# A change to a kernel

A Trainium2 kernel in raw Bass for eight cores. Each change is traced through the code before it is run; then its result is given, and at the end why.

## The inputs

From the reference program:

~~~python
kernel_name = 'mk_seq_preln_d1_jaxref_2048_41bc7e'
def setup_inputs(seed: int = 0):
    np.random.seed(seed)
    _w = jnp.asarray
    def _L0_attn_setup():
        import jax, jax.numpy as jnp
        import numpy as np
        B, S, DIM = (2, 2048, 2048)
        H, HD = (16, 128)
        WIN = 512
        ROPE_BASE = 10000.0
        INIT_STD = 0.02
        def _rope(x, cos, sin):
            x1 = x[..., 0::2]
            x2 = x[..., 1::2]
            c = cos[None, None]
            s = sin[None, None]
            r1 = x1 * c - x2 * s
            r2 = x1 * s + x2 * c
            return jnp.stack([r1, r2], axis=-1).reshape(x.shape)
        key = jax.random.key(seed)
        ks = jax.random.split(key, 5)
        x = jax.random.normal(ks[0], (B, S, DIM), dtype=jnp.float32)
        Wq = jax.random.normal(ks[1], (DIM, DIM), dtype=jnp.float32) * INIT_STD
        Wk = jax.random.normal(ks[2], (DIM, DIM), dtype=jnp.float32) * INIT_STD
        Wv = jax.random.normal(ks[3], (DIM, DIM), dtype=jnp.float32) * INIT_STD
        Wo = jax.random.normal(ks[4], (DIM, DIM), dtype=jnp.float32) * INIT_STD
        return {'x': x, 'Wq': Wq, 'Wk': Wk, 'Wv': Wv, 'Wo': Wo}
    _L0_attn_in = _L0_attn_setup()
    def _L0_ffn_setup():
        import jax, jax.numpy as jnp
        import numpy as np
        key = jax.random.key(seed)
        k1, k2, k3, k4, k5 = jax.random.split(key, 5)
        B, L, H, N = (2, 2048, 2048, 8192)
        x = jax.random.normal(k1, (B, L, H), dtype=jnp.float32)
        W0 = jax.random.normal(k2, (N, H), dtype=jnp.float32) * (1.0 / np.sqrt(H))
        bias0 = jax.random.normal(k3, (N,), dtype=jnp.float32) * 0.02
        W1 = jax.random.normal(k4, (H, N), dtype=jnp.float32) * (1.0 / np.sqrt(N))
        bias1 = jax.random.normal(k5, (H,), dtype=jnp.float32) * 0.02
        return {'x': x, 'W0': W0, 'bias0': bias0, 'W1': W1, 'bias1': bias1}
    _L0_ffn_in = _L0_ffn_setup()
    _d = {
        "L0_attn_x": _L0_attn_in["x"],
        "L0_attn_Wq": _L0_attn_in["Wq"],
        "L0_attn_Wk": _L0_attn_in["Wk"],
        "L0_attn_Wv": _L0_attn_in["Wv"],
        "L0_attn_Wo": _L0_attn_in["Wo"],
        "L0_ffn_W0": _L0_ffn_in["W0"],
        "L0_ffn_bias0": _L0_ffn_in["bias0"],
        "L0_ffn_W1": _L0_ffn_in["W1"],
        "L0_ffn_bias1": _L0_ffn_in["bias1"],
    }
    _x0 = _d["L0_attn_x"]
    _d["L0_attn_x"] = jax.random.normal(jax.random.fold_in(jax.random.key(seed), 1), (2, 8192, 2048), dtype=_x0.dtype)
    del _x0
    return _d
~~~

## The kernel

This version passes the check below. Parts that the changes do not touch are left out, as marked.

~~~python
import numpy as np
import ml_dtypes
from contextlib import ExitStack
import concourse.bass as bass
import concourse.mybir as mybir
from concourse.bass_utils import run_bass_kernel_spmd
F32 = mybir.dt.float32
BF16 = mybir.dt.bfloat16
U16 = mybir.dt.uint16
AF = mybir.ActivationFunctionType
OP = mybir.AluOpType
BF = ml_dtypes.bfloat16
B, S, D, H, HD, WIN = 2, 8192, 2048, 16, 128, 512
TOWN = 2048
CTX = TOWN + WIN
DFF = 8192
SCALE = float(HD) ** -0.5
NEGM = -1.0e9
EPS = 1e-5
NU = 8
NT1 = CTX // 128
NT2 = TOWN // 128
NPROJ = 28 * NU
NITEM = NPROJ + 4 * NT2
NSTEP = 32 * NU
NGRP = NSTEP // 4
WR1 = 8
WR2 = 5
NKC, NVC, NQC = 6, 6, 4
KB = 1024
def proj_items():
    items = []
    for u in range(NU):
        for b in range(5):
            items += [("K", u, b, 0), ("K", u, b, 1), ("V", u, b, 0), ("V", u, b, 1)]
            if b:
                items += [("Q", u, b, 0), ("Q", u, b, 1)]
    for t in range(NT2):
        items += [("Y", t, fc, 0) for fc in range(4)]
    return items
ITEMS = proj_items()
ITEM_AT = {it: k for k, it in enumerate(ITEMS)}
LAST_OF_BLOCK = {(u, b): max(k for k, it in enumerate(ITEMS[:NPROJ]) if it[1:3] == (u, b))
                 for u in range(NU) for b in range(5)}
ROPES = [k for k, it in enumerate(ITEMS) if it[0] in "KQ"]
ROPE_NO = {k: r for r, k in enumerate(ROPES)}
VS = [k for k, it in enumerate(ITEMS) if it[0] == "V"]
V_NO = {k: r for r, k in enumerate(VS)}
DREL = [k for k, it in enumerate(ITEMS) if it[0] != "V"]
DREL_NO = {k: r for r, k in enumerate(DREL)}
def step_of(i):
    u, r = divmod(i, 32)
    qb, r = divmod(r, 8)
    hh, qc = divmod(r, 4)
    return u, qb, hh, qc
def last_step(u, qb):
    return (u * 4 + qb) * 8 + 7
def step_slot(i):
    u, r = divmod(i, 32)
    if u == 0:
        pos = 23 + r * 23 / 32
    elif u == 1:
        pos = 46 + r * 6 / 8
    else:
        pos = 28 * u + 14 + r * 7 / 8
    return int(4 * pos)
def ln_slot(t):
    b, j = divmod(t, 4)
    return (2, 6, 10, 13)[j] if b == 1 else 16 + 24 * (b - 2) + 6 * j + 1
def plan():
    at = {}
    for i in range(NSTEP):
        h = step_slot(i)
        assert h not in at
        at[h] = i
    for d in range(4):
        at[step_slot(NSTEP - 1) + 4 * (d + 1)] = NSTEP + d
    lns = {ln_slot(t): t for t in range(4, NT1)}
    lds = {ln_slot(t) + 2: t for t in range(4, NT1)}
    ev = [("X", t) for t in range(4)]
    ev += [("LS", 0), ("LC", 0), ("X", 4), ("TB", 0), ("LS", 1), ("LT", 0), ("LC", 1), ("X", 5),
           ("LS", 2), ("LT", 1), ("LD", 0), ("LC", 2), ("X", 6), ("LS", 3), ("LT", 2), ("LD", 1),
           ("LC", 3), ("X", 7), ("LT", 3), ("LD", 2), ("LD", 3),
           ("LS", 4), ("LC", 4), ("X", 8), ("TB", 1), ("LS", 5)]
    blocks = {4 * LAST_OF_BLOCK[(u, b)] + 4: 5 * u + b for u in range(NU) for b in range(5)}
    turn = {}
    outs = {}
    lnr = {4 * (NPROJ + 4 * t + 4) + 1: t for t in range(NT2 - 1)}
    lnp = {4 * (NPROJ + 4 * t + 4) + 2 * j + 2: (t, j) for t in range(NT2 - 1) for j in range(4)}
    lt2 = []
    for h in range(4 * NITEM):
        k, q = divmod(h, 4)
        i = at.get(h)
        if q == 0 and k:
            ev.append(("RA", k - 1))
        if h in lds:
            ev.append(("LD", lds[h]))
        if i is not None:
            if i >= 7 and (i - 7) % 4 == 0:
                ev.append(("M", (i - 7) // 4))
            if i < NSTEP:
                ev.append(("S", i))
            if 1 <= i <= NSTEP:
                ev.append(("E", i - 1))
        if q == 0 and k >= 2 and ITEMS[k - 2][0] in "KQ":
            ev.append(("RD", k - 2))
        if q == 0 and k and ITEMS[k - 1][0] == "Y":
            ev.append(("RD", k - 1))
            if ITEMS[k - 1][2] == 3:
                ev.append(("LA", ITEMS[k - 1][1]))
        if i is not None:
            if 2 <= i <= NSTEP + 1:
                ev.append(("N", i - 2))
            if 3 <= i <= NSTEP + 2:
                turn[h + 1] = i - 3
            if i >= 7 and (i - 7) % 4 == 0:
                outs[h + 1] = (i - 7) // 4
        if h in lns:
            t = lns[h]
            ev.append(("LT", t))
            if t + 1 < NT1:
                ev.append(("LC", t + 1))
            if t + 2 < NT1:
                ev.append(("LS", t + 2))
            if t + 5 < NT1:
                ev.append(("X", t + 5))
            if t + 1 == NT1 - 1:
                ev.append(("MSK", 0))
        if h in blocks and blocks[h] + 2 < 5 * NU:
            ev.append(("TB", blocks[h] + 2))
        ev.append(("P", k, q))
        if h in turn:
            ev.append(("T", turn[h]))
        if h in outs:
            ev.append(("O", outs[h]))
        if h in lnr:
            ev.append(("LR", lnr[h]))
        if h in lnp:
            ev.append(("LP",) + lnp[h])
        if ITEMS[k][0] == "Y" and q == 3:
            w = k - NPROJ
            if w % 4 == 1 and w >= 5:
                lt2.append(("T2", (w - 5) // 4, 0))
            if w % 4 == 2 and w >= 6:
                lt2.append(("T2", (w - 6) // 4, 1))
        if lt2 and h not in turn and h - 1 not in turn:
            ev.append(lt2.pop(0))
    ev += lt2
    ev += [("RD", NITEM - 1), ("LA", NT2 - 1)] + [("LR", NT2 - 1)] + [("LP", NT2 - 1, j) for j in range(4)]
    ev += [("F1", 0, 0), ("T2", NT2 - 1, 0),
           ("F1", 0, 1), ("T2", NT2 - 1, 1)]
    ev += [("F1", 0, n) for n in range(2, 64)]
    ev += [("F2", 0, fc) for fc in range(4)]
    ev += [("F1", 1, n) for n in range(64)]
    ev += [("F2", 1, fc) for fc in range(4)]
    return ev
PLAN = plan()
T_USE = {}
for _e in PLAN:
    if _e[0] in ("T", "T2"):
        T_USE[_e] = len(T_USE)
def evicted(k):
    if ITEMS[k][0] == "V":
        return "sVev", V_NO[k] + 1
    return "sDrel", DREL_NO[k] + 1
def f2_order():
    order = [(t, n) for t in range(8) for n in range(8)]
    order += [(t, n) for n in range(8, 56) for t in range(8)]
    order += [(t, n) for t in range(8) for n in range(56, 64)]
    return order
F2_ORDER = f2_order()
def f2_piece_end(fc_no, q):
    if q >= 14:
        return "sF2", 8 * fc_no + 8
    return "sW1", 13 * fc_no + max(q, 1)
def ring2(j):
    half, r = divmod(j, 128)
    if r < 64:
        return half, "w0", r, 0
    return half, "w1", (r - 64) // 16, (r - 64) % 16
def ring2_end(j):
    half, kind, a, q = ring2(j)
    if kind == "w0":
        return "sF1", 64 * half + a + 1
    return f2_piece_end(4 * half + a, q)
def build_nc():
    nc = bass.Bass("TRN2", target_bir_lowering=False, dynamic_dma_scratch_size=16384)
    def dram_in(name, shape, dtype=F32):
        return nc.dram_tensor(name, shape, dtype, kind="ExternalInput").ap()
# ... lines 190 to 200 left out
    o_sp = nc.dram_tensor("o_sp", [4, 128, 8192], BF16, kind="Internal").ap()
    y_sp = nc.dram_tensor("y_sp", [TOWN, D], F32, kind="Internal").ap()
    l2_sp = nc.dram_tensor("l2_sp", [2, 128, 8, 2048], BF16, kind="Internal").ap()
    out = nc.dram_tensor("out", [TOWN, D], F32, kind="ExternalOutput").ap()
    base = (nc.sbuf_base + 63) // 64 * 64
    def sb(name, cols, dtype, kb):
        return nc.alloc_sbuf_tensor_at(name, [128, cols], dtype, offset=base + int(kb * KB))
    ln1T = [sb(f"ln1T{b}", 8192, BF16, 16 * b) for b in range(5)]
    wr = [sb(f"wr{j}", 2048, BF16, 80 + 4 * j) for j in range(WR1)]
# ... lines 210 to 235 left out
    idm = sb("idm_s", 128, BF16, 204)
# ... lines 237 to 248 left out
    with ctx:
        e = ctx.enter_context
        psA = e(nc.psum_tensor("psA", [128, 1024], F32))
        psB = e(nc.psum_tensor("psB", [128, 1024], F32))
        psS = e(nc.psum_tensor("psS", [128, 1024], F32))
        psTO = e(nc.psum_tensor("psTO", [128, 1024], F32))
        wide = [psA, psB, psS, psTO]
        psS16 = psS.bitcast(BF16)
        psT16 = psTO.bitcast(BF16)
        def bank(n):
            return wide[n // 2][:, (n % 2) * 512:(n % 2) * 512 + 512]
        names = (["sIdm", "sEps", "sB0", "sMsk", "sHal", "sHm", "sSt", "sAl", "sLn", "sLT", "sLda", "sLdb",
# ... lines 261 to 263 left out
                 + [f"sX{j}" for j in range(4)] + [f"sTab{j}" for j in range(2)]
                 + [f"sWr{j}" for j in range(WR1)] + [f"sWf{j}" for j in range(WR2)]
                 + [f"sWo{j}" for j in range(4)] + [f"sOst{j}" for j in range(2)]
                 + [f"sOT{j}" for j in range(2)] + [f"sXy{j}" for j in range(3)]
                 + [f"sYst{j}" for j in range(3)] + [f"sL2s{j}" for j in range(2)]
                 + [f"sYb{j}" for j in range(8)] + [f"sOut{j}" for j in range(8)])
        sem = {n: e(nc.semaphore(n)) for n in names}
        def chunk_end(u, b):
            return last_step(u, min(b, 3))
        with nc.Block() as blk:
            @blk.gpsimd
            def _(p):
                for j in range(6 * NU):
                    u, r = divmod(j, 6)
                    if 1 <= j <= 7:
                        p.wait_ge(sem["sSt"], (2, 3, 3, 5, 6, 14, 14)[j - 1])
                    if j >= WR1:
                        uo, ro = divmod(j - WR1, 6)
                        kind = ("K", "K", "V", "V", "Q", "Q")[ro]
                        which = (0, 1, 1, 1, 0, 1)[ro]
                        p.wait_ge(sem["sP"], ITEM_AT[(kind, uo, 4, which)] + 1)
                    p.dma_start(wr[j % WR1][:], wqkv[j, :, :]).then_inc(sem[f"sWr{j % WR1}"], 16)
                for fc in range(4):
                    p.wait_ge(sem["sP"], LAST_OF_BLOCK[(NU - 1, fc)] + 1)
                    for q in range(4):
                        p.dma_start(wo[fc][:, q * 2048:(q + 1) * 2048],
                                    wo_r[4 * fc + q, :, :]).then_inc(sem[f"sWo{fc}"], 16)
                p.wait_ge(sem["sO"], NGRP)
                for j in range(256):
                    half, kind, a, q = ring2(j)
                    if j < WR2:
                        p.wait_ge(sem["sP"], NPROJ + 24 + 8 * j)
                    else:
                        name, value = ring2_end(j - WR2)
                        p.wait_ge(sem[name], value)
                    src = w0_r[a, :, :] if kind == "w0" else w1_r[16 * a + q, :, :]
                    p.dma_start(wf[j % WR2][:], src).then_inc(sem[f"sWf{j % WR2}"], 16)
            @blk.sync
            def _(s):
                s.dma_start(idm[:], idm_in).then_inc(sem["sIdm"], 16)
                yload = [0]
                def ost_done(grp):
                    for j in range(2):
                        n = (grp - j) // 2 + 1
                        if n > 0:
                            s.wait_ge(sem[f"sOst{j}"], 16 * n)
                def load_yb(ei):
                    half, r = divmod(ei, 32)
                    fc, t = divmod(r, 8)
                    if ei >= 8:
                        s.wait_ge(sem[f"sOut{t}"], 16 * (ei // 8))
                    row = (half * 8 + t) * 128
                    s.dma_start(yb[t][:], y_sp[row:row + 128, fc * 512:(fc + 1) * 512]
                                ).then_inc(sem[f"sYb{t}"], 16)
                for ev in PLAN:
                    if ev[0] == "X":
                        t = ev[1]
                        if t >= 4:
                            s.wait_ge(sem["sLn"], t - 3)
                        s.dma_start(xb[t % 4][:], x_ctx[t * 128:(t + 1) * 128, :]
                                    ).then_inc(sem[f"sX{t % 4}"], 16)
                    elif ev[0] == "TB":
                        n = ev[1]
                        if n >= 2:
                            uo, bo = divmod(n - 2, 5)
                            lastk = max(k for k in ROPES if k <= LAST_OF_BLOCK[(uo, bo)])
                            s.wait_ge(sem["sKQ"], ROPE_NO[lastk] + 1)
                        s.dma_start(tab[n % 2][:], tab_in[n % 5, :, :]
                                    ).then_inc(sem[f"sTab{n % 2}"], 16)
                    elif ev[0] == "MSK":
                        s.wait_ge(sem["sLn"], NT1 - 1)
                        s.dma_start(msk[:], msk_in).then_inc(sem["sMsk"], 16)
                        s.dma_start(hal[:], hal_in).then_inc(sem["sHal"], 16)
# ... lines 337 to 348 left out
                    elif ev[0] == "P" and ev[2] == 0:
                        k = ev[1]
                        w = k - NPROJ
                        if w == -4:
                            s.wait_ge(sem["sP"], LAST_OF_BLOCK[(NU - 2, 4)] + 1)
                            s.dma_start(yt[0][:], x_ctx[WIN:WIN + 128, :]
                                        ).then_inc(sem["sXy0"], 16)
                        if w == -2:
                            s.wait_ge(sem["sP"], ITEM_AT[("K", NU - 1, 4, 1)] + 1)
                            s.dma_start(yt[1][:], x_ctx[WIN + 128:WIN + 256, :]
                                        ).then_inc(sem["sXy1"], 16)
                        if w == 1:
                            s.wait_ge(sem["sP"], NPROJ)
                            s.dma_start(yt[2][:], x_ctx[WIN + 256:WIN + 384, :]
                                        ).then_inc(sem["sXy2"], 16)
# ... lines 364 to 366 left out
                        if w == 18:
                            ost_done(4 * (8 * (NU - 1)) // 4 + 5)
                            s.wait_ge(sem["sP"], NPROJ + 16)
                            s.dma_start(oT[0][:], o_sp[2, :, :]).then_inc(sem["sOT0"], 16)
                        if w == 34:
                            ost_done(NGRP - 1)
                            s.wait_ge(sem["sP"], NPROJ + 32)
                            s.dma_start(oT[1][:], o_sp[3, :, :]).then_inc(sem["sOT1"], 16)
                        if w == 46:
# ... lines 376 to 397 left out
                    elif ev[0] == "F1":
                        if ev[1:] == (0, 60):
                            s.wait_ge(sem["sTc"], len(T_USE))
                            for j in range(3):
                                s.wait_ge(sem[f"sYst{j}"], 16 * ((NT2 - 1 - j) // 3 + 1))
# ... lines 403 to 418 left out
                        if 4 * half + fc < 7:
                            for t in range(8):
                                load_yb(32 * half + 8 * fc + 8 + t)
                for t in range(8):
                    s.wait_ge(sem[f"sOut{t}"], 16 * 8)
            @blk.tensor
            def _(tn):
                tn.wait_ge(sem["sIdm"], 16)
                for ev in PLAN:
                    if ev[0] == "LT":
                        t = ev[1]
                        tn.wait_ge(sem["sLn"], t + 1)
                        if t >= 2:
                            tn.wait_ge(sem["sLda"], t - 1)
                        if t >= 4:
                            tn.wait_ge(sem["sLdb"], t - 3)
                        pt = (psS16, psT16)[t % 2]
                        for ic in range(16):
                            ins = tn.transpose(pt[:, ic * 128:(ic + 1) * 128],
                                               lnb[t % 2][:, ic * 128:(ic + 1) * 128], idm[:])
                        ins.then_inc(sem["sLT"], 1)
                    elif ev[0] == "P":
                        k, q = ev[1:]
                        kind, u, b, x = ITEMS[k]
                        pb = bank(k % 4)
                        if q == 0:
                            if k >= 4:
                                name, value = evicted(k - 4)
                                tn.wait_ge(sem[name], value)
                            if kind in "KVQ":
                                if u == 0 and kind == "K" and x == 0:
                                    tn.wait_ge(sem["sLda"], 4 * (b + 1))
                                    tn.wait_ge(sem["sLdb"], 4 * b + 2)
                                if (kind == "K" and b == 0) or (kind == "Q" and b == 1):
                                    j = 6 * u + x + (4 if kind == "Q" else 0)
                                    tn.wait_ge(sem[f"sWr{j % WR1}"], 16 * (j // WR1 + 1))
                                if kind == "V" and b == 0 and x == 0:
                                    for j in (6 * u + 2, 6 * u + 3):
                                        tn.wait_ge(sem[f"sWr{j % WR1}"], 16 * (j // WR1 + 1))
                            else:
                                if u == 0:
                                    tn.wait_ge(sem[f"sWo{b}"], 64)
                                if u % 4 == 0 and b == 0:
                                    tn.wait_ge(sem[f"sOT{(u // 4) % 2}"], 16 * (u // 8 + 1))
                        if kind in "KQ":
                            w = wr[(6 * u + x + (4 if kind == "Q" else 0)) % WR1]
                            for i in range(4 * q, 4 * q + 4):
                                ins = tn.matmul(pb, w[:, i * 128:(i + 1) * 128],
                                                ln1T[b][:, i * 512:(i + 1) * 512],
                                                start=(i == 0), stop=(i == 15))
                        elif kind == "V":
                            half, i0 = q // 2, q % 2 * 8
                            tt = 2 * x + half
                            pv = pb[:, half * 256:half * 256 + 256]
                            w = wr[(6 * u + 2 + i0 // 8) % WR1]
                            for i in range(i0, i0 + 8):
                                ins = tn.matmul(pv, ln1T[b][:, i * 512 + tt * 128:
                                                            i * 512 + (tt + 1) * 128],
                                                w[:, (i % 8) * 256:(i % 8 + 1) * 256],
                                                start=(i == 0), stop=(i == 15))
                        else:
                            ob = oT[(u // 4) % 2]
                            for h in range(4 * q, 4 * q + 4):
                                ins = tn.matmul(pb, ob[:, h * 512 + (u % 4) * 128:
                                                       h * 512 + (u % 4 + 1) * 128],
                                                wo[b][:, h * 512:(h + 1) * 512],
                                                start=(h == 0), stop=(h == 15))
                        if q == 3:
                            ins.then_inc(sem["sP"], 1)
                    elif ev[0] == "S":
                        i = ev[1]
                        u, qb, hh, qc = step_of(i)
                        if hh == 0 and qc == 0:
                            lastk = ITEM_AT[("Q", u, qb + 1, 1)]
                            tn.wait_ge(sem["sKQ"], ROPE_NO[lastk] + 1)
                        if i:
                            tn.wait_ge(sem["sTtr"], i)
                        else:
                            tn.wait_ge(sem["sLda"], NT1)
                            tn.wait_ge(sem["sLdb"], NT1 - 2)
                        qt = qc_[(4 * u + qb) % NQC][:, hh * 512 + qc * 128:hh * 512 + (qc + 1) * 128]
                        k0 = kc[(5 * u + qb) % NKC]
                        k1 = kc[(5 * u + qb + 1) % NKC]
                        n0 = 512 - qc * 128
                        cuts = sorted({0, n0, 512, 640})
                        for lo, hi in zip(cuts[:-1], cuts[1:]):
                            kt, c0 = (k0, hh * 512 + qc * 128) if lo < n0 else (k1, hh * 512 - n0)
                            ins = tn.matmul(psS[:, lo:hi], qt, kt[:, c0 + lo:c0 + hi],
                                            start=True, stop=True)
                        ins.then_inc(sem["sS"], 1)
                    elif ev[0] == "T":
                        i = ev[1]
# ... lines 511 to 514 left out
                        for j in range(4):
                            ins = tn.transpose(psT16[:, j * 128:(j + 1) * 128],
                                               pex[i % 4][:, j * 128:(j + 1) * 128], idm[:])
                        ins.then_inc(sem["sT"], 1)
                    elif ev[0] == "O":
                        gi = ev[1]
                        u, qb, hh, _q = step_of(4 * gi)
                        tn.wait_ge(sem["sTri"], gi + 1)
                        tn.wait_ge(sem["sVev"], V_NO[ITEM_AT[("V", u, qb + 1, 1)]] + 1)
                        if gi:
                            tn.wait_ge(sem["sOe"], gi)
                        for n, jc in enumerate((3, 4, 0, 1, 2, 5, 6, 7)):
# ... lines 527 to 536 left out
                            ins = tn.matmul(psTO[:, 512 + lo * 128:512 + (hi + 1) * 128], vt, src,
                                            start=(n == 0), stop=(n == 7))
                        ins.then_inc(sem["sO"], 1)
                    elif ev[0] == "T2":
                        t, r = ev[1:]
# ... lines 542 to 544 left out
                        for jj in range(8):
                            ic = 8 * r + jj
                            ins = tn.transpose(psT16[:, jj * 128:(jj + 1) * 128],
                                               ln2b[t % 2][:, ic * 128:(ic + 1) * 128], idm[:])
                        ins.then_inc(sem["sT"], 1)
                    elif ev[0] == "F1":
                        half, n = ev[1:]
# ... lines 552 to 565 left out
                        for i in range(16):
                            for c in range(2):
                                ins = tn.matmul(pp[:, c * 512:(c + 1) * 512],
                                                wf[j % WR2][:, i * 128:(i + 1) * 128],
                                                lv[:, 4 * c:4 * c + 4, i, :],
                                                start=(i == 0), stop=(i == 15))
                        ins.then_inc(sem["sF1"], 1)
                    elif ev[0] == "F2":
                        half, fc = ev[1:]
# ... lines 575 to 577 left out
                        for t, n in F2_ORDER:
# ... lines 579 to 600 left out
                            if n == 63:
                                ins.then_inc(sem["sF2"], 1)
                            elif t == 7 and n % 4 == 3 and 7 <= n < 56:
                                ins.then_inc(sem["sW1"], 1)
            @blk.scalar
            def _(sc):
                al = [0]
                sc.wait_ge(sem["sEps"], 1)
                sc.activation(rstdl[:, 3:4], eps_t[:], AF.Ln, bias=eps_t[:])
                def rstd_chain(t, done):
                    j = t % 4
                    sc.wait_ge(sem[done[0]], done[1])
# ... lines 613 to 622 left out
                    al[0] += 1
                def normalise(t, dst, src):
                    j = t % 4
                    return sc.activation(dst, src, AF.Identity, scale=rstd[:, j:j + 1],
                                         bias=nmr[:, j:j + 1])
                for ev in PLAN:
                    if ev[0] == "LC":
                        t = ev[1]
                        rstd_chain(t, ("sSt", t + 1))
                        sc.wait_ge(sem["sAl"], al[0])
                        if t >= 2:
                            sc.wait_ge(sem["sLT"], t - 1)
                        normalise(t, lnb[t % 2][:], xb[t % 4][:]).then_inc(sem["sLn"], 1)
                    elif ev[0] == "LD":
                        t = ev[1]
                        sc.wait_ge(sem["sLT"], t + 1)
                        dst = ln1T[t // 4][:].rearrange("p (i s) -> p i s", i=16)[
                            :, 8:16, (t % 4) * 128:(t % 4 + 1) * 128]
                        pt = (psS16, psT16)[t % 2]
                        if t >= 2:
                            sc.copy(dst, pt[:, 1024:2048].rearrange("p (i s) -> p i s", i=8)
                                    ).then_inc(sem["sLdb"], 1)
                    elif ev[0] == "RA":
                        k = ev[1]
                        kind, u, b, x = ITEMS[k]
                        pb = bank(k % 4)
                        if kind == "Y":
                            continue
                        sc.wait_ge(sem["sP"], k + 1)
                        if kind in "KQ":
                            r = ROPE_NO[k]
                            if r >= 2:
                                sc.wait_ge(sem["sRp"], r - 1)
                            pr = wide[(k % 4) // 2]
                            c0 = (k % 2) * 512
                            sc.copy(e2[r % 2][0:64, :], pr[64:128, c0:c0 + 512])
                            sc.copy(e2[r % 2][64:128, :], pr[0:64, c0:c0 + 512]
                                    ).then_inc(sem["sE2"], 1)
                        else:
                            c = 5 * u + b
                            if c >= NVC:
                                uo, bo = divmod(c - NVC, 5)
                                sc.wait_ge(sem["sO"], chunk_end(uo, bo) // 4 + 1)
                            sc.copy(vc[c % NVC][:, x * 512:(x + 1) * 512], pb
                                    ).then_inc(sem["sVev"], 1)
# ... lines 668 to 684 left out
                    elif ev[0] == "O":
                        gi = ev[1]
                        sc.wait_ge(sem["sO"], gi + 1)
                        if gi >= 2:
                            sc.wait_ge(sem[f"sOst{gi % 2}"], 16 * (gi // 2))
                        sc.copy(ost[gi % 2][:], psTO[:, 512:1024]).then_inc(sem["sOe"], 1)
                    elif ev[0] == "LR":
                        t = ev[1]
# ... lines 693 to 714 left out
            def _(v):
                v.memset(eps_t[:], EPS).then_inc(sem["sEps"], 1)
                nst = [0]
                for ev in PLAN:
                    if ev[0] == "LS":
# ... lines 720 to 723 left out
                        for q in range(4):
                            ins = v.bn_stats(stats[:, so + 6 * q:so + 6 * q + 6],
                                             xb[j][:, q * 512:(q + 1) * 512])
                        ins.then_inc(sem["sRec"], 1)
                        nst[0] += 1
                        v.wait_ge(sem["sRec"], nst[0])
                        v.bn_aggr(aggr[:, 2 * j:2 * j + 2], stats[:, so:so + 24]
                                  ).then_inc(sem["sRec"], 1)
                        nst[0] += 1
                        v.wait_ge(sem["sRec"], nst[0])
                        v.tensor_scalar(nmean[:, j:j + 1], aggr[:, 2 * j:2 * j + 1], -1.0, None,
                                        OP.mult).then_inc(sem["sSt"], 1)
                    elif ev[0] == "LD":
                        t = ev[1]
                        ni = 16 if t < 2 else 8
                        v.wait_ge(sem["sLT"], t + 1)
                        dst = ln1T[t // 4][:].rearrange("p (i s) -> p i s", i=16)[
                            :, 0:ni, (t % 4) * 128:(t % 4 + 1) * 128]
                        pt = (psS16, psT16)[t % 2]
                        v.tensor_copy(dst, pt[:, 0:ni * 128].rearrange("p (i s) -> p i s", i=ni)
                                      ).then_inc(sem["sLda"], 1)
                    elif ev[0] == "RD":
                        k = ev[1]
                        kind, u, b, x = ITEMS[k]
                        pb = bank(k % 4)
                        if kind in "KQ":
                            r = ROPE_NO[k]
                            n = 5 * u + b
# ... lines 752 to 771 left out
                        elif kind == "Y":
                            t, fc = u, b
                            j = t % 3
                            if fc == 0:
                                v.wait_ge(sem[f"sXy{j}"], 16 * (t // 3 + 1))
                            v.wait_ge(sem["sP"], k + 1)
                            yc = yt[j][:, fc * 512:(fc + 1) * 512]
                            v.tensor_tensor(yc, pb, yc, OP.add).then_inc(sem["sDrel"], 1)
                            v.wait_ge(sem["sDrel"], DREL_NO[k] + 1)
                            so = (t % 2) * 24
# ... lines 782 to 794 left out
                    elif ev[0] == "S":
                        i = ev[1]
                        u, qb, hh, qc = step_of(i)
                        if i == 0:
                            v.wait_ge(sem["sMsk"], 16)
                            v.wait_ge(sem["sHal"], 16)
                            v.wait_ge(sem["sLn"], NT1)
                        if i >= 2:
                            v.wait_ge(sem["sE"], i - 1)
# ... lines 804 to 809 left out
                        v.copy_predicated(psS[:, 0:128], msk[:, 0:128].bitcast(U16),
                                          psS[:, 512:640]).then_inc(sem["sMka"], 1)
                        v.wait_ge(sem["sMka"], i + 1)
                        v.tensor_scalar(sneg[i % 2][:], psS[:, 0:512], -SCALE, 3.0e38,
# ... lines 814 to 855 left out
    return nc
def _host_prep(inputs):
    x = np.asarray(inputs["L0_attn_x"], dtype=np.float32)
    wq = np.asarray(inputs["L0_attn_Wq"], dtype=np.float32)
# ... lines 860 to 866 left out
    perm = np.concatenate([
        h * HD + np.concatenate([np.arange(0, HD, 2), np.arange(1, HD, 2)])
        for h in range(H)])
    def by_head(w):
        return w.T[:, perm].reshape(16, 128, H, HD).transpose(2, 1, 0, 3).reshape(NU, 2, 128, 2048)
    wv_r = wv.T.reshape(2, 8, 128, NU, 256).transpose(3, 0, 2, 1, 4).reshape(NU, 2, 128, 2048)
# ... lines 873 to 882 left out
    idm = np.eye(128, dtype=BF)
    p = np.arange(128)[:, None]
    w = np.arange(128)[None, :]
    msk = np.ascontiguousarray(np.concatenate([w <= p, p > w, p <= w], axis=1).astype(BF))
    def per_core_inputs(core):
        q = core % 4
        b = core // 4
# ... lines 890 to 908 left out
    return [per_core_inputs(c) for c in range(8)]
def kernel(**inputs):
    in_maps = _host_prep(inputs)
    nc = build_nc()
    res = run_bass_kernel_spmd(nc, in_maps, core_ids=list(range(8)))
    x = np.asarray(inputs["L0_attn_x"])
    full = np.empty((B, S, D), dtype=np.float32)
    for c in range(8):
        b, q = c // 4, c % 4
        full[b, q * TOWN:(q + 1) * TOWN, :] = res.results[c]["out"]
    return full
~~~

## The check

Each version is built for the chip and then run in the instruction-level simulator with its race detector on. The run must end, and the outputs must be finite and agree with the reference within bounds. A version can fail by a data race, a semaphore race, a deadlock, NaN or inf, wrong values, a read of memory that it has not written, or a refusal by the build. The simulator fills memory that was never written with NaN and refuses most reads of bytes that still belong to an earlier tile. The race detector takes semaphore waits and drains, with what follows from them, as order. Queue order serves between TensorE's matmuls and transposes, except in the row-tile case below; on another engine it does not order a compute instruction's write after an earlier compute instruction's read, whatever the distance. It also counts as data races, when nothing orders them, two engines on one PSUM bank and 32-partition quadrant, reads included; two matmuls from different row tiles of one tiling mode into one bank and quadrant; and two Pool instructions in which different Q7 cores both read or both write the same 16 partitions, the cores being counted from each operand's start partition. A wait on an engine's compute instruction covers its earlier compute instructions. Most reads of SBUF or PSUM bytes last written under another tensor's name are refused, padding included.

## Change 1, to the kernel above

~~~diff
--- before.py
+++ after.py
@@ -64,9 +64,48 @@
     else:
         pos = 28 * u + 14 + r * 7 / 8
     return int(4 * pos)
-def ln_slot(t):
-    b, j = divmod(t, 4)
-    return (2, 6, 10, 13)[j] if b == 1 else 16 + 24 * (b - 2) + 6 * j + 1
+def tiles_of_block(b, turns):
+    k0, k1, v0 = (ITEM_AT[(kind, 0, b, x)] for kind, x in (("K", 0), ("K", 1), ("V", 0)))
+    ev = []
+    for j in range(4):
+        ev += [("P", k0, j), ("P", k1, j)] + turns[j]
+        ev += [("P", v0 + j // 2, 2 * (j % 2)), ("P", v0 + j // 2, 2 * (j % 2) + 1)]
+        if j == 1:
+            ev.append(("RA", v0))
+    return ev
+def prologue():
+    def p(k, qs=range(4)):
+        return [("P", k, q) for q in qs]
+    def turn(t):
+        ev = [("LT", t), ("LD", t)]
+        if t + 1 < NT1:
+            ev.append(("LC", t + 1))
+        if t + 2 < NT1:
+            ev.append(("LS", t + 2))
+        return ev
+    ev = [("X", t) for t in range(4)] + [("TB", 0)] + [("X", t) for t in range(4, 8)]
+    ev += [("TB", 1), ("X", 8), ("X", 9), ("TB", 2)] + [("X", t) for t in range(10, 14)]
+    ev += [("TB", 3)] + [("X", t) for t in range(14, 18)] + [("TB", 4), ("X", 18), ("X", 19),
+                                                            ("MSK", 0)]
+    ev += [("LS", 0), ("LC", 0), ("LS", 1), ("LT", 0), ("WU", 20), ("LC", 1), ("LD", 0),
+           ("LS", 2), ("LT", 1), ("WU", 28), ("LC", 2), ("LD", 1), ("LS", 3), ("LT", 2),
+           ("WU", 28), ("LC", 3), ("LD", 2), ("LT", 3), ("WU", 12), ("LD", 3)]
+    ev += p(0) + [("RA", 0)] + p(1) + [("RA", 1), ("RD", 0)]
+    ev += p(2, (0, 1)) + p(3, (0, 1)) + [("RD", 1), ("LS", 4)] + p(2, (2, 3)) + [("RA", 2)]
+    ev += [("LC", 4), ("LS", 5)] + p(3, (2, 3)) + [("RA", 3), ("WU", 44)] + turn(4)
+    ev += tiles_of_block(1, [[("WU", 8)] + turn(5), [("WU", 8)] + turn(6),
+                             [("WU", 8), ("LT", 7), ("LD", 7), ("LS", 8)], []])
+    ev += [("RA", 4), ("RD", 4), ("RA", 5), ("RD", 5), ("LC", 8), ("LS", 9), ("RA", 7)]
+    ev += p(8) + turn(8) + [("RA", 8)] + p(9) + [("RD", 8), ("RA", 9), ("RD", 9)]
+    ev += tiles_of_block(2, [turn(9), turn(10), turn(11), turn(12)])
+    ev += [("RA", 10), ("RD", 10), ("RA", 11), ("RD", 11), ("RA", 13)]
+    ev += p(14) + [("RA", 14)] + p(15, (0,)) + turn(13) + p(15, (1, 2, 3))
+    ev += [("RD", 14), ("RA", 15), ("RD", 15)]
+    ev += tiles_of_block(3, [turn(14), turn(15), turn(16), turn(17)])
+    ev += [("RA", 16), ("RD", 16), ("RA", 17), ("RD", 17), ("RA", 19)]
+    ev += p(20, (0, 1)) + turn(18) + p(20, (2, 3)) + [("RA", 20)] + p(21, (0,)) + turn(19)
+    ev += p(21, (1, 2, 3))
+    return ev
 def plan():
     at = {}
     for i in range(NSTEP):
@@ -75,26 +114,18 @@
         at[h] = i
     for d in range(4):
         at[step_slot(NSTEP - 1) + 4 * (d + 1)] = NSTEP + d
-    lns = {ln_slot(t): t for t in range(4, NT1)}
-    lds = {ln_slot(t) + 2: t for t in range(4, NT1)}
-    ev = [("X", t) for t in range(4)]
-    ev += [("LS", 0), ("LC", 0), ("X", 4), ("TB", 0), ("LS", 1), ("LT", 0), ("LC", 1), ("X", 5),
-           ("LS", 2), ("LT", 1), ("LD", 0), ("LC", 2), ("X", 6), ("LS", 3), ("LT", 2), ("LD", 1),
-           ("LC", 3), ("X", 7), ("LT", 3), ("LD", 2), ("LD", 3),
-           ("LS", 4), ("LC", 4), ("X", 8), ("TB", 1), ("LS", 5)]
+    ev = prologue()
     blocks = {4 * LAST_OF_BLOCK[(u, b)] + 4: 5 * u + b for u in range(NU) for b in range(5)}
     turn = {}
     outs = {}
     lnr = {4 * (NPROJ + 4 * t + 4) + 1: t for t in range(NT2 - 1)}
     lnp = {4 * (NPROJ + 4 * t + 4) + 2 * j + 2: (t, j) for t in range(NT2 - 1) for j in range(4)}
     lt2 = []
-    for h in range(4 * NITEM):
+    for h in range(88, 4 * NITEM):
         k, q = divmod(h, 4)
         i = at.get(h)
         if q == 0 and k:
             ev.append(("RA", k - 1))
-        if h in lds:
-            ev.append(("LD", lds[h]))
         if i is not None:
             if i >= 7 and (i - 7) % 4 == 0:
                 ev.append(("M", (i - 7) // 4))
@@ -115,17 +146,6 @@
                 turn[h + 1] = i - 3
             if i >= 7 and (i - 7) % 4 == 0:
                 outs[h + 1] = (i - 7) // 4
-        if h in lns:
-            t = lns[h]
-            ev.append(("LT", t))
-            if t + 1 < NT1:
-                ev.append(("LC", t + 1))
-            if t + 2 < NT1:
-                ev.append(("LS", t + 2))
-            if t + 5 < NT1:
-                ev.append(("X", t + 5))
-            if t + 1 == NT1 - 1:
-                ev.append(("MSK", 0))
         if h in blocks and blocks[h] + 2 < 5 * NU:
             ev.append(("TB", blocks[h] + 2))
         ev.append(("P", k, q))
@@ -156,9 +176,12 @@
     return ev
 PLAN = plan()
 T_USE = {}
+P_DONE = {}
 for _e in PLAN:
     if _e[0] in ("T", "T2"):
         T_USE[_e] = len(T_USE)
+    if _e[0] == "P" and _e[2] == 3:
+        P_DONE[_e[1]] = len(P_DONE) + 1
 def evicted(k):
     if ITEMS[k][0] == "V":
         return "sVev", V_NO[k] + 1
@@ -275,8 +298,12 @@
             def _(p):
                 for j in range(6 * NU):
                     u, r = divmod(j, 6)
-                    if 1 <= j <= 7:
-                        p.wait_ge(sem["sSt"], (2, 3, 3, 5, 6, 14, 14)[j - 1])
+                    if j == 0:
+                        p.wait_ge(sem["sX2"], 16)
+                    if j == 4:
+                        p.wait_ge(sem["sX2"], 32)
+                    if j in (6, 7):
+                        p.wait_ge(sem["sSt"], 12 + j)
                     if j >= WR1:
                         uo, ro = divmod(j - WR1, 6)
                         kind = ("K", "K", "V", "V", "Q", "Q")[ro]
@@ -320,6 +347,8 @@
                         t = ev[1]
                         if t >= 4:
                             s.wait_ge(sem["sLn"], t - 3)
+                        if t in (4, 8):
+                            s.wait_ge(sem[f"sWr{t // 2}"], 16)
                         s.dma_start(xb[t % 4][:], x_ctx[t * 128:(t + 1) * 128, :]
                                     ).then_inc(sem[f"sX{t % 4}"], 16)
                     elif ev[0] == "TB":
@@ -430,44 +459,63 @@
                         tn.wait_ge(sem["sLn"], t + 1)
                         if t >= 2:
                             tn.wait_ge(sem["sLda"], t - 1)
-                        if t >= 4:
-                            tn.wait_ge(sem["sLdb"], t - 3)
+                        if t >= 10:
+                            tn.wait_ge(sem["sLdb"], t - 9)
                         pt = (psS16, psT16)[t % 2]
                         for ic in range(16):
                             ins = tn.transpose(pt[:, ic * 128:(ic + 1) * 128],
                                                lnb[t % 2][:, ic * 128:(ic + 1) * 128], idm[:])
                         ins.then_inc(sem["sLT"], 1)
+                    elif ev[0] == "WU":
+                        for _j in range(ev[1]):
+                            tn.matmul(psB[:, 512:640], idm[:], idm[:], start=True, stop=True)
                     elif ev[0] == "P":
                         k, q = ev[1:]
                         kind, u, b, x = ITEMS[k]
                         pb = bank(k % 4)
+                        by_tile = u == 0 and 1 <= b <= 3 and kind in "KV"
+                        if by_tile and kind == "K" and x == 0:
+                            t = 4 * b + q
+                            tn.wait_ge(sem["sLda"], t + 1)
+                            if t >= 8:
+                                tn.wait_ge(sem["sLdb"], t - 7)
+                        if kind == "V" and u == 0 and b == 0 and q == 2 and x == 0:
+                            tn.wait_ge(sem["sWr3"], 16)
                         if q == 0:
                             if k >= 4:
                                 name, value = evicted(k - 4)
                                 tn.wait_ge(sem[name], value)
                             if kind in "KVQ":
-                                if u == 0 and kind == "K" and x == 0:
+                                if u == 0 and kind == "K" and x == 0 and not by_tile:
                                     tn.wait_ge(sem["sLda"], 4 * (b + 1))
-                                    tn.wait_ge(sem["sLdb"], 4 * b + 2)
+                                    if b:
+                                        tn.wait_ge(sem["sLdb"], 4 * b - 4)
                                 if (kind == "K" and b == 0) or (kind == "Q" and b == 1):
                                     j = 6 * u + x + (4 if kind == "Q" else 0)
                                     tn.wait_ge(sem[f"sWr{j % WR1}"], 16 * (j // WR1 + 1))
                                 if kind == "V" and b == 0 and x == 0:
-                                    for j in (6 * u + 2, 6 * u + 3):
+                                    for j in (6 * u + 2, 6 * u + 3)[:2 if u else 1]:
                                         tn.wait_ge(sem[f"sWr{j % WR1}"], 16 * (j // WR1 + 1))
                             else:
                                 if u == 0:
                                     tn.wait_ge(sem[f"sWo{b}"], 64)
                                 if u % 4 == 0 and b == 0:
                                     tn.wait_ge(sem[f"sOT{(u // 4) % 2}"], 16 * (u // 8 + 1))
-                        if kind in "KQ":
+                        if kind == "K" and by_tile:
+                            w = wr[x]
+                            for i in range(16):
+                                ins = tn.matmul(pb[:, q * 128:(q + 1) * 128],
+                                                w[:, i * 128:(i + 1) * 128],
+                                                ln1T[b][:, i * 512 + q * 128:i * 512 + (q + 1) * 128],
+                                                start=(i == 0), stop=(i == 15))
+                        elif kind in "KQ":
                             w = wr[(6 * u + x + (4 if kind == "Q" else 0)) % WR1]
                             for i in range(4 * q, 4 * q + 4):
                                 ins = tn.matmul(pb, w[:, i * 128:(i + 1) * 128],
                                                 ln1T[b][:, i * 512:(i + 1) * 512],
                                                 start=(i == 0), stop=(i == 15))
                         elif kind == "V":
-                            half, i0 = q // 2, q % 2 * 8
+                            half, i0 = (q % 2, q // 2 * 8) if u == b == 0 else (q // 2, q % 2 * 8)
                             tt = 2 * x + half
                             pv = pb[:, half * 256:half * 256 + 256]
                             w = wr[(6 * u + 2 + i0 // 8) % WR1]
@@ -475,7 +523,8 @@
                                 ins = tn.matmul(pv, ln1T[b][:, i * 512 + tt * 128:
                                                             i * 512 + (tt + 1) * 128],
                                                 w[:, (i % 8) * 256:(i % 8 + 1) * 256],
-                                                start=(i == 0), stop=(i == 15))
+                                                start=(i == 0 and (half == 0 or u + b > 0)),
+                                                stop=(i == 15 and (half == 1 or u + b > 0)))
                         else:
                             ob = oT[(u // 4) % 2]
                             for h in range(4 * q, 4 * q + 4):
@@ -495,7 +544,7 @@
                             tn.wait_ge(sem["sTtr"], i)
                         else:
                             tn.wait_ge(sem["sLda"], NT1)
-                            tn.wait_ge(sem["sLdb"], NT1 - 2)
+                            tn.wait_ge(sem["sLdb"], NT1 - 8)
                         qt = qc_[(4 * u + qb) % NQC][:, hh * 512 + qc * 128:hh * 512 + (qc + 1) * 128]
                         k0 = kc[(5 * u + qb) % NKC]
                         k1 = kc[(5 * u + qb + 1) % NKC]
@@ -635,20 +684,21 @@
                         normalise(t, lnb[t % 2][:], xb[t % 4][:]).then_inc(sem["sLn"], 1)
                     elif ev[0] == "LD":
                         t = ev[1]
+                        if t < 8:
+                            continue
                         sc.wait_ge(sem["sLT"], t + 1)
                         dst = ln1T[t // 4][:].rearrange("p (i s) -> p i s", i=16)[
                             :, 8:16, (t % 4) * 128:(t % 4 + 1) * 128]
                         pt = (psS16, psT16)[t % 2]
-                        if t >= 2:
-                            sc.copy(dst, pt[:, 1024:2048].rearrange("p (i s) -> p i s", i=8)
-                                    ).then_inc(sem["sLdb"], 1)
+                        sc.copy(dst, pt[:, 1024:2048].rearrange("p (i s) -> p i s", i=8)
+                                ).then_inc(sem["sLdb"], 1)
                     elif ev[0] == "RA":
                         k = ev[1]
                         kind, u, b, x = ITEMS[k]
                         pb = bank(k % 4)
                         if kind == "Y":
                             continue
-                        sc.wait_ge(sem["sP"], k + 1)
+                        sc.wait_ge(sem["sP"], P_DONE[k])
                         if kind in "KQ":
                             r = ROPE_NO[k]
                             if r >= 2:
@@ -735,7 +785,7 @@
                                         OP.mult).then_inc(sem["sSt"], 1)
                     elif ev[0] == "LD":
                         t = ev[1]
-                        ni = 16 if t < 2 else 8
+                        ni = 16 if t < 8 else 8
                         v.wait_ge(sem["sLT"], t + 1)
                         dst = ln1T[t // 4][:].rearrange("p (i s) -> p i s", i=16)[
                             :, 0:ni, (t % 4) * 128:(t % 4 + 1) * 128]
~~~

### Trace

1. The diff, in order.
- `ln_slot` goes. `tiles_of_block` and `prologue` come, giving the first 22 items (k = 0 to 21) a hand-written event order.
- `plan()` starts from `prologue()`, and its main loop begins at h = 88 (k = 22). The `lns`/`lds` blocks go.
- `P_DONE` records the order in which items finish.
- Pool: the first `wr` loads wait on `sX2` and `sSt`.
- Sync: X 4 waits on `sWr2` and X 8 on `sWr4`.
- Tensor: the `sLdb` thresholds change. A new `WU` event writes `psB[:, 512:640]`. K runs by tile in blocks 1 to 3. V of block 0 is interleaved in halves with fewer start flags.
- Scalar: LD is skipped below t = 8, and RA waits on `P_DONE`.
- Vector: LD copies 16 chunks for t < 8.

2. Handover at h = 88. The prologue ends with `p(21, (1, 2, 3))` after RA 20. The main loop emits RA 21, RD 20 and TB 5 (blocks key 4*21+4 = 88), then P 22. RD 21 follows at k = 23. TB 0 to 4 and X 0 to 19 are all in the prologue. Nothing is lost at the seam.

3. Pool and sync. Could the `sX2 >= 16` wait be met by a later load's increments? X 6 is issued after X 4, and X 4 waits `sWr2 >= 16`, which comes after the j = 0 wait. `sX2 >= 32` needs X 6, and X 10 comes after X 8, which waits on `sWr4` (j = 4). Both waits are closed by those lines. For deadlock: j = 0 needs only X 2, j = 1 to 3 need nothing more, and j = 4 needs X 6, which needs `sLn >= 3`. TB 2 waits for RD 1, TB 3 for RD 9 and TB 4 for RD 15. X 10, X 14 and X 18 sit behind them, and LS 10, LS 14 and LS 18 come after those RDs in the list. No cycle shows.

4. LD counts. The scalar half now starts at t = 8. LT t >= 10 waits `sLdb >= t - 9`, so LT 10 waits for 1, which is LD 8. LT 8 and LT 9 wait `sLda` 7 and 8, covering LD 6 and LD 7, all copied by Vector. K tile 8 waits `sLdb >= 1`, tile 15 waits for 8, block 4 waits for 12, and S 0 waits for NT1-8 = 12. Twenty tiles less eight is 12, so these agree.

5. V of block 0. q = 0 is half 0 with i 0..7 and start at i = 0. q = 1 is half 1 with i 0..7 and no start. The Trainium skill's PSUM page says a first matmul clears the written bits of the whole bank, so half 1 finds clear bits and overwrites. q = 2 and 3 then add. `wr[2]` serves q = 0 and 1, `wr[3]` serves q = 2 and 3, and `sWr3` is waited for at k = 2, q = 2, ahead of k = 3's. The arithmetic holds.

6. By-tile K and V, block 1. K 4 and K 5 write 128 columns per q, each a complete group of 16, so a later start clears only bits of finished data. V at j uses item 6 + j//2 with half j%2, so tt = j, the tile whose K was just waited for. Completion order is 6, 4, 5, 7, hence `P_DONE` = 5, 6, 7, 8, and RA uses it. The RD body for K/Q is left out, so its wait cannot be judged.

7. The WU target. `bank(n)` is `wide[n // 2][:, (n % 2) * 512 : ...]`, so bank 3 is `psB[:, 512:1024]`. WU writes `psB[:, 512:640]`, the first 128 columns of bank 3. Who else uses bank 3? Items with k % 4 == 3 do: k = 3, 7, 11. The first WUs (20, 28, 28, 12) precede P 0, and k = 3 later starts with its own start flag on the same queue, so those are harmless. `idm` is covered by `sIdm`.

8. The fifth WU. The list reads `p(3, (2, 3)) + [("RA", 3), ("WU", 44)] + turn(4)`. On Tensor, P 3 ends with `ins.then_inc(sem["sP"], 1)`, making sP = 4. RA is not a Tensor event. Next comes `tn.matmul(psB[:, 512:640], idm[:], idm[:], start=True, stop=True)` 44 times, with no wait in the branch. On Scalar, RA 3 waits `sP >= 4` and then copies `pb`, bank 3 in full, into `vc[0][:, 512:1024]`, incrementing `sVev` to 2. Does Tensor wait for `sVev >= 2` before WU? The only such wait is `evicted(3)` at P 7, q = 0, which comes far later. The last Tensor waits before WU are for `sWr3` and earlier evictions, none of which can imply RA 3, since RA 3 needs sP = 4. So a Tensor write and a Scalar read of the same bank and quadrants are unordered. The write also destroys V data: the identity would replace columns 0..127 of item 3.

9. The WU 8 events in block 1. The j = 0 one comes after P 4 and P 5, which wait only for `sDrel` 1 and 2, so RA 3 is still not ordered before it. The j = 1 and j = 2 ones precede P 7. They add nothing worse.

10. LS events, counted. LS 4 and LS 5 are explicit. turn(4) gives LS 6, turn(5) LS 7, turn(6) LS 8. The third list then has `("LS", 8)` again, followed by LS 9. Vector therefore increments `sSt` ten times by the end of the second LS 8, while LC 9 waits through `("sSt", t + 1)` for 10, a value met before LS 9 has finished. LC 8 waits for 9, met by the first LS 8, while the second rewrites `aggr[:, 0:2]` and `nmean[:, 0:1]`. Parts of rstd_chain and the LS head are left out, but the printed `nmean` write has no visible guard against LC 8. This is a second likely data race, later in time.

11. Weighing. The plan advances without a cycle up to P 3, and the first fault met is WU 44 against RA 3 on bank 3, present on every schedule because no semaphore joins the two. The doubled LS 8 comes later and is of the same kind. Wrong values would follow in V, but the detector should speak first. The forecast is a data race, a PSUM bank conflict on bank 3 between Tensor's filler matmuls and Scalar's eviction of item 3.

Verdict before the run: it fails with a data race (chance of passing: 3 in 100).

### Result

The version failed with a data race.

~~~text
PsumBankConflict: PSUM bank conflict (core 0): Activation READ(psB) and the earlier PE WRITE(psB) both use PSUM bank 3, partitions 0-31, and nothing orders them: the earlier instruction is PE instruction #277 and engine Activation is only synchronized with PE instructions through #248.
Prior Instruction I-1763 :  PE Matmult out=[dt.float32@psB_set+512:[[1024, 128], [1, 128]]] in=[dt.bfloat16@idm_s_190_set:[[128, 128], [1, 128]], dt.bfloat16@idm_s_190_set:[[128, 128], [1, 128]]] start_tensor_calc=True stop_tensor_calc=True tile_size=(128, 128) tile_position=(0, 0) 
Current Instruction I-20914 : ACT TensorCopy out=[dt.bfloat16@vc0_62_set+512:[[1024, 128], [1, 512]]] in=[dt.float32@psB_set+512:[[1024, 128], [1, 512]]]  update:S[sVev]++1
~~~

## Trying a fix

Step 8 found it: PE #277 lies in `("WU", 44)`, while Activation's read of bank 3 (RA 3) is ordered only through #248, the end of P 3. The later fillers need a drained bank; psTO needs no added wait. Step 10's second `("LS", 8)` must also go.

~~~diff
--- before.py
+++ after.py
@@ -95,5 +95,5 @@
     ev += [("LC", 4), ("LS", 5)] + p(3, (2, 3)) + [("RA", 3), ("WU", 44)] + turn(4)
     ev += tiles_of_block(1, [[("WU", 8)] + turn(5), [("WU", 8)] + turn(6),
-                             [("WU", 8), ("LT", 7), ("LD", 7), ("LS", 8)], []])
+                             [("WU", 8), ("LT", 7), ("LD", 7)], []])
     ev += [("RA", 4), ("RD", 4), ("RA", 5), ("RD", 5), ("LC", 8), ("LS", 9), ("RA", 7)]
     ev += p(8) + turn(8) + [("RA", 8)] + p(9) + [("RD", 8), ("RA", 9), ("RD", 9)]
@@ -468,6 +468,7 @@
                         ins.then_inc(sem["sLT"], 1)
                     elif ev[0] == "WU":
+                        pw = psTO[:, 0:128] if ev[1] in (8, 44) else psB[:, 512:640]
                         for _j in range(ev[1]):
-                            tn.matmul(psB[:, 512:640], idm[:], idm[:], start=True, stop=True)
+                            tn.matmul(pw, idm[:], idm[:], start=True, stop=True)
                     elif ev[0] == "P":
                         k, q = ev[1:]
~~~

P 0 waits for `sLda` 4, so LD 3 has drained psTO before WU 44 and the first WU 8. P 4 waits for 6 and 7 before the other two, covering LD 5. LT 5 and LT 7 overwrite the filler. Each LS now occurs once, so `sSt` reaches t + 1 with its own tile. The risk is the left-out RD body: it may rely on `sP` in item order, which blocks 1 to 3 no longer keep. Chance of passing: 84 in 100.

The patched version passed the check.

The run confirms that the psTO target clears the bank 3 conflict; the patched version was not run on a chip. The patch cures the fault and keeps all fillers, with no added wait. No run tested the removed `("LS", 8)` alone, so that hunk is not proven, though the printed counts support it. The feared dependence of the left-out RD body on item order did not show.

## Why change 1 failed

The deciding rule is that two engines on one PSUM bank and quadrant need order between them; it is in the message and in the Trainium skill's PSUM page. Before the change, the next TensorE write to bank 3 after item 3 was item 7's, behind the `sVev` wait of `evicted(3)`.

A chip would be harmed (not run): that page reports PSUM_COLLISION and wrong reads.

The trace in hindsight. The forecast was right, and step 8 decided it.

Step 8 has one false detail, "The last Tensor waits before WU are for `sWr3` and earlier evictions". Eviction waits need `k >= 4`, so Tensor has made none by then.

Step 9 says that P 4 and P 5 "wait only for `sDrel` 1 and 2". That is false: P 4 at q = 0 also waits for `sLda >= 5`, which is LD 4 on Vector. No printed wait makes LD 4 follow RA 3, so the step's conclusion about the first WU 8 stands. The two later ones come after LT 5, whose wait for LC 5 places them after RA 3. The failing run does not show step 9's filler, since #277 lies among the 44.

Step 10's second LS 8 recounts correctly: ten `sSt` increments by its end, with LC 9 waiting for 10. It rests partly on the left-out LS head and rstd_chain, and no run showed its race. The patched version drops that duplicate. Step 6 left the K/Q RD wait open, and that body stays unprinted; the patched version passed with it unchanged.

To carry over. When filler matmuls are added to keep TensorE busy, list, at each insertion point, the last access by another engine to the bank and quadrants they write, and find the Tensor wait that covers it; the next such access must in turn be ordered after the filler. Fillers harmless before the first item can overwrite a finished result later on.
